# A change to a kernel

A Trainium2 kernel in Tile for eight cores. Each change is traced through the code before it is run; then its result is given, and at the end why.

## The inputs

From the reference program:

~~~python
kernel_name = 'mk_conv_attn_hybrid_d2_conv_nchw512_r4_e19f9f'
~~~

The reference program's inputs, by name, type and shape, before any split over the cores:

~~~text
x: bfloat16 [16, 128, 16, 16]
L0_conv_Wq: bfloat16 [128, 128, 3, 3]
L0_conv_Wk: bfloat16 [128, 128, 3, 3]
L0_conv_Wv: bfloat16 [128, 128, 3, 3]
L0_conv_Wc: bfloat16 [128, 128, 3, 3]
L0_conv_gamma: bfloat16 [128]
L0_conv_beta: bfloat16 [128]
L1_attn_wq_s: bfloat16 [128, 128]
L1_attn_wk_s: bfloat16 [128, 128]
L1_attn_wv_r: bfloat16 [128, 32]
L1_attn_wq_r: bfloat16 [128, 128]
L1_attn_wk_ret: bfloat16 [16, 16]
L1_attn_w_out: bfloat16 [128, 128]
L1_ffn_Wg: bfloat16 [128, 8]
L1_ffn_W1: bfloat16 [8, 128, 512]
L1_ffn_W2: bfloat16 [8, 512, 128]
~~~

## The kernel

This version passes the check below.

~~~python
import numpy as np
import ml_dtypes
from contextlib import ExitStack
from concourse import mybir
import concourse.bass as bass
from concourse.libnrt import PhysicalAddress, get_dma_mask_from_physical, logical_to_physical_core_id
BF = mybir.dt.bfloat16
F32 = mybir.dt.float32
U32 = mybir.dt.uint32
ACT = mybir.ActivationFunctionType
ALU = mybir.AluOpType
AX = mybir.AxisListType
GROUPS = [list(range(8))]
WHY = "the core index is in range(8), so the clamped row is in range"
def input_shard_spec():
    return {}
def _consts():
    p = np.arange(128)
    ident = np.eye(128)
    center = np.eye(128) - 1.0 / 128
    ones = np.full((128, 128), 1.0 / 128)
    maskneg = np.where((p[:, None] % 8) == (p[None, :] // 16), 0.0, -1e30)
    block = ((p[:, None] // 16) == (p[None, :] // 16)).astype(np.float64)
    rep = ((p[:, None] % 16) == (p[None, :] % 16)).astype(np.float64) * (p[:, None] < 16)
    c = np.concatenate([ident, center, ones, maskneg, block, rep], axis=1).astype(ml_dtypes.bfloat16)
    nl = (p // 8) % 2
    g = [(nl == n).astype(np.float32)[:, None] / (64 * 512) * np.ones((1, 128), np.float32) for n in range(2)]
    g.append(np.tile(np.arange(8, dtype=np.float32)[None], (128, 1)))
    return c, np.ascontiguousarray(np.concatenate(g, axis=1).astype(np.float32))
def kernel(tc, ins, outs):
    nc = tc.nc
    out = outs[0]
    x = ins["x"]
    cnp, gnp = _consts()
    cten = nc.inline_tensor(cnp, name="kconst_bf")
    gten = nc.inline_tensor(gnp, name="kconst_g")
    with ExitStack() as es:
        es.enter_context(tc.manual_schedule())
        sb = es.enter_context(tc.sbuf_pool(name="sb", bufs=1))
        wk = es.enter_context(tc.sbuf_pool(name="wk", bufs=2))
        es0 = es.enter_context(ExitStack())
        ps0 = es0.enter_context(tc.psum_pool(name="ps0", bufs=8))
        pid = nc.sync.partition_id()
        pidv = nc.vector.partition_id()
        pidp = nc.gpsimd.partition_id()
        def psP(shape, dt=F32):
            return ps0.tile(shape, dt, name="psP", tag="P", bufs=8)
        cst = sb.tile([128, 6, 128], BF, name="cst")
        xl = sb.tile([128, 16, 4, 16], BF, name="xl")
        wn = [sb.tile([128, 128, 9], BF, name=f"wn{i}") for i in range(4)]
        G = sb.tile([128, 264], F32, name="G")
        wsrc = [ins[w].rearrange("o i a b -> o (i a b)") for w in ("L0_conv_Wq", "L0_conv_Wk", "L0_conv_Wv", "L0_conv_Wc")]
        def wload(eng, i):
            eng.dma_start(out=wn[i][:].rearrange("p a b -> p (a b)"), in_=wsrc[i])
        nc.scalar.dma_start(out=cst[:].rearrange("p a b -> p (a b)")[:, 0:128], in_=cten[:, 0:128])
        wload(nc.scalar, 0)
        nc.scalar.preload_act_table_set("natural_log_exp_and_others")
        start = nc.s_assert_within(nc.sync.snap(2 * pid - 1 + (pid == 0) - (pid == 7)), 0, 12, skip_runtime_bounds_check_because=WHY)
        nc.sync.dma_start(out=xl[:], in_=x.rearrange("n c h w -> c n h w")[:, :, bass.ds(start, 4), :])
        wload(nc.sync, 1)
        wload(nc.sync, 2)
        nc.sync.dma_start(out=cst[:].rearrange("p a b -> p (a b)")[:, 128:768], in_=cten[:, 128:768])
        wload(nc.scalar, 3)
        xo = sb.tile([128, 2, 256], BF, name="xo")
        nc.sync.dma_start(out=xo[:], in_=x.rearrange("n c h w -> c n (h w)")[:, bass.ds(2 * pid, 2), :])
        wqs = sb.tile([128, 8, 16], BF, name="wqs")
        wks = sb.tile([128, 8, 16], BF, name="wks")
        wqr = sb.tile([128, 128], BF, name="wqr")
        wvr = sb.tile([128, 32], BF, name="wvr")
        wout = sb.tile([128, 128], BF, name="wout")
        wkr = sb.tile([16, 16], BF, name="wkr")
        gb = sb.tile([128, 2], BF, name="gb")
        wg = sb.tile([128, 8], BF, name="wg")
        warm = sb.tile([128, 512], BF, name="warm")
        nc.vector.memset(warm[:].bitcast(U32), 0)
        pn = sb.tile([128, 16, 6, 18], BF, name="pn")
        pv = sb.tile([128, 6, 18, 16], BF, name="pv")
        nc.vector.memset(pn[:].rearrange("p a b c -> p (a b c)").bitcast(U32), 0)
        nc.gpsimd.memset(pv[:].rearrange("p a b c -> p (a b c)").bitcast(U32), 0)
        eps5 = sb.tile([128, 1], F32, name="eps5")
        nc.vector.memset(eps5[:], 1e-5)
        nhalf = sb.tile([128, 2], F32, name="nhalf")
        nc.vector.memset(nhalf[:], -0.5)
        rv = nc.s_assert_within(nc.vector.snap(1 + (pidv == 0) - (pidv == 7)), 0, 2, skip_runtime_bounds_check_because=WHY)
        rp = nc.s_assert_within(nc.gpsimd.snap(1 + (pidp == 0) - (pidp == 7)), 0, 2, skip_runtime_bounds_check_because=WHY)
        im = [sb.tile([128, 18, 18], BF, name=f"im{b}") for b in range(2)]
        ev = sb.tile([128, 16, 256], BF, name="ev")
        wqp = sb.tile([128, 8, 32], BF, name="wqp")
        wkp = sb.tile([128, 8, 32], BF, name="wkp")
        rva = [sb.tile([128, 2, 33], BF, name=f"rva{b}") for b in range(2)]
        wcat = sb.tile([128, 160], BF, name="wcat")
        nc.gpsimd.dma_start(out=wqr[:], in_=ins["L1_attn_wq_r"][:, :])
        nc.gpsimd.dma_start(out=wkr[:], in_=ins["L1_attn_wk_ret"][:, :])
        nc.gpsimd.dma_start(out=wvr[:], in_=ins["L1_attn_wv_r"][:, :])
        for b in range(2):
            nc.gpsimd.memset(im[b][:].rearrange("p b c -> p (b c)").bitcast(U32), 0)
        nc.gpsimd.tensor_copy(pv[:, bass.ds(rp, 4), 1:17, :], xl[:].rearrange("c n r w -> c r w n"))
        nc.gpsimd.dma_start(out=G[:], in_=gten[:, :])
        nc.gpsimd.dma_start(out=gb[:, 0:1], in_=ins["L0_conv_gamma"].rearrange("(p o) -> p o", o=1))
        nc.gpsimd.dma_start(out=gb[:, 1:2], in_=ins["L0_conv_beta"].rearrange("(p o) -> p o", o=1))
        nc.sync.dma_start(out=wqs[:].rearrange("p a b -> p (a b)"), in_=ins["L1_attn_wq_s"][:, :])
        nc.sync.dma_start(out=wks[:].rearrange("p a b -> p (a b)"), in_=ins["L1_attn_wk_s"][:, :])
        nc.sync.dma_start(out=wout[:], in_=ins["L1_attn_w_out"][:, :])
        nc.sync.dma_start(out=wg[:], in_=ins["L1_ffn_Wg"][:, :])
        w1 = sb.tile([128, 8, 512], BF, name="w1")
        w2 = sb.tile([128, 8, 4, 128], BF, name="w2")
        for q in range(2):
            s = slice(4 * q, 4 * q + 4)
            nc.sync.dma_start(out=w1[:, s, :], in_=ins["L1_ffn_W1"].rearrange("e d f -> d e f")[:, s, :])
            nc.sync.dma_start(out=w2[:, s, :, :], in_=ins["L1_ffn_W2"].rearrange("e (p k) d -> p e k d", k=4)[:, s, :, :])
        nc.gpsimd.memset(wqp[:].rearrange("p a b -> p (a b)").bitcast(U32), 0)
        nc.gpsimd.memset(wkp[:].rearrange("p a b -> p (a b)").bitcast(U32), 0)
        for b in range(2):
            nc.gpsimd.memset(rva[b][:], 1.0)
        nc.gpsimd.tensor_copy(wcat[:, 128:144], wvr[:, 16:32])
        nc.gpsimd.tensor_tensor(wcat[:, 144:160], wvr[:, 0:16], wvr[:, 16:32], ALU.subtract)
        nc.gpsimd.tensor_copy(wqp[:, :, 0:16], wqs[:])
        nc.gpsimd.tensor_copy(wkp[:, :, 0:16], wks[:])
        gbf = sb.tile([128, 2], F32, name="gbf")
        nc.gpsimd.tensor_copy(gbf[:], gb[:])
        nc.gpsimd.memset(ev[:].rearrange("p a b -> p (a b)").bitcast(U32), 0)
        ident = cst[:, 0, :]
        cent = cst[:, 1, :]
        onesm = cst[:, 2, :]
        mneg = cst[:, 3, :]
        bmask = cst[:, 4, :]
        rep = cst[0:16, 5, :]
        iota = G[:, 256:264]
        wpd = psP([128, 512])
        def dummy(n, m=512, pd=wpd):
            for _ in range(n):
                nc.tensor.matmul(pd[:, 0:m], warm[:, 0:128], warm[:, 0:m], start=True, stop=True)
        wt = [[sb.tile([128, 5 - z, 128], BF, name=f"wt{i}{z}") for z in range(2)] for i in range(4)]
        wtc = [sb.tile([128, n, 128], BF, name=f"wtc{z}") for z, n in enumerate((4, 4, 1))]
        def tap(w, t):
            return w[t // 5][:, t % 5, :]
        def wtrans_pe(i):
            pts = [psP([128, 5 - z, 128], BF) for z in range(2)]
            for t in range(9):
                nc.tensor.transpose(pts[t // 5][:, t % 5, :], wn[i][:, :, t], ident)
            return pts
        def conv_qk(i):
            p = psP([128, 16, 2, 16])
            for t in range(9):
                kh, kw = t // 3, t % 3
                nc.tensor.matmul(p[:], tap(wt[i], t), pn[:, :, 1 + kh:3 + kh, kw:kw + 16], start=(t == 0), stop=(t == 8))
            return p[:].rearrange("c n r w -> c n (r w)")
        nc.vector.tensor_copy(pn[:, :, bass.ds(rv, 4), 1:17], xl[:])
        dummy(7)
        pt0 = wtrans_pe(0)
        nc.scalar.copy(wt[0][0][:], pt0[0][:])
        nc.scalar.copy(wt[0][1][:], pt0[1][:])
        dummy(2)
        pq = conv_qk(0)
        pt1 = wtrans_pe(1)
        nc.scalar.copy(wt[1][0][:], pt1[0][:])
        nc.vector.tensor_copy(wt[1][1][:], pt1[1][:])
        pt2 = wtrans_pe(2)
        q_ = sb.tile([128, 4, 128], BF, name="q_")
        nc.scalar.activation(q_[:].rearrange("c a (n x) -> c a n x", x=8), pq.rearrange("c n (a x) -> c a n x", x=8), ACT.Copy, scale=float(1.0 / np.sqrt(128.0)))
        pk = conv_qk(1)
        nc.vector.tensor_copy(wt[2][1][:], pt2[1][:])
        nc.scalar.copy(wt[2][0][:], pt2[0][:])
        k_ = sb.tile([128, 4, 128], BF, name="k_")
        nc.scalar.copy(k_[:].rearrange("c a (x n) -> c (a x) n", x=8), pk.rearrange("c n w -> c w n"))
        pvt = [psP([128, 2, 128]) for _ in range(2)]
        def conv_v(a):
            r, h = a // 2, a % 2
            for t in range(9):
                kh, kw = t // 3, t % 3
                nc.tensor.matmul(pvt[r][:, h, :], pv[:, 1 + r + kh, kw + 8 * h:kw + 8 * h + 8, :].rearrange("c w n -> c (w n)"), tap(wt[2], t), start=(t == 0), stop=(t == 8))
        conv_v(0)
        pS = [psP([128, 2, 128]) for _ in range(2)]
        for a in range(4):
            nc.tensor.matmul(pS[a // 2][:, a % 2, :], ident, mneg, start=True, stop=False)
            nc.tensor.matmul(pS[a // 2][:, a % 2, :], q_[:, a, :], k_[:, a, :], start=False, stop=True)
        for a in range(1, 4):
            conv_v(a)
        nmax = [sb.tile([128, 2], F32, name=f"nmax{r}") for r in range(2)]
        E = [sb.tile([128, 2, 128], BF, name=f"E{r}") for r in range(2)]
        ssum = [sb.tile([128, 2], F32, name=f"ssum{r}") for r in range(2)]
        rs = [sb.tile([128, 2], F32, name=f"rs{r}") for r in range(2)]
        vt = [sb.tile([128, 2, 128], BF, name=f"vt{r}") for r in range(2)]
        ET = [sb.tile([128, 2, 128], BF, name=f"ET{r}") for r in range(2)]
        a2a = sb.tile([128, 4, 128], BF, name="a2a")
        for r in range(2):
            nc.vector.tensor_reduce(nmax[r][:], pS[r][:], AX.X, ALU.max, negate=True)
        for r in range(2):
            for h in range(2):
                nc.scalar.activation(E[r][:, h, :], pS[r][:, h, :], ACT.Exp, bias=nmax[r][:, h:h + 1], accum_out=ssum[r][:, h:h + 1])
        nc.vector.tensor_copy(vt[0][:], pvt[0][:])
        nc.vector.tensor_copy(vt[1][:], pvt[1][:])
        pK = psP([128, 16])
        nc.tensor.matmul(pK[:], rep, wkr[:], start=True, stop=True)
        pE = [psP([128, 2, 128], BF) for _ in range(2)]
        pV = [psP([128, 2, 128]) for _ in range(2)]
        for r in range(2):
            for h in range(2):
                nc.tensor.transpose(pE[r][:, h, :], E[r][:, h, :], ident)
        nc.vector.tensor_copy(ET[0][:], pE[0][:])
        nc.scalar.copy(ET[1][:], pE[1][:])
        for r in range(2):
            nc.vector.reciprocal(rs[r][:], ssum[r][:])
            for h in range(2):
                nc.tensor.matmul(pV[r][:, h, :], ET[r][:, h, :], vt[r][:, h, :], start=True, stop=True)
        nc.vector.tensor_tensor(a2a[:, 0:2], pV[0][:], rs[0][:].unsqueeze(2).to_broadcast([128, 2, 128]), ALU.mult)
        for h in range(2):
            nc.scalar.activation(a2a[:, 2 + h, :], pV[1][:, h, :], ACT.Copy, scale=rs[1][:, h:h + 1])
        y = sb.tile([128, 512], BF, name="y")
        with tc.collective(replica_groups=GROUPS, shared_outs=[y[:]], sems=1) as cc:
            (rsem,) = cc.sems
            inc = cc.remote_dma_broadcast_einops(y[:], a2a[:].rearrange("p a b -> p (a b)"), remote_sem=rsem, rearrange="R (S a) f -> S (R a) f")
            cc.wait_inc(rsem, inc, acquire=[y[:]])
        cc = es.enter_context(tc.collective(replica_groups=GROUPS, shared_outs=[ev[:]], sems=3))
        wkb = sb.tile([128, 8, 16], BF, name="wkb")
        nc.vector.tensor_tensor(wkb[:], bmask.rearrange("p (a b) -> p a b", a=8), pK[:].unsqueeze(1).to_broadcast([128, 8, 16]), ALU.mult)
        pcs = [psP([128, 4, 128]) for _ in range(2)]
        for t in range(8):
            nc.tensor.matmul(pcs[t // 4][:, t % 4, :], wn[3][:, :, t], cent, start=True, stop=True)
        nc.scalar.copy(wtc[0][:], pcs[0][:])
        pW = psP([128, 2, 128], BF)
        nc.tensor.transpose(pW[:, 0, :], wkb[:].rearrange("p a b -> p (a b)"), ident)
        nc.tensor.transpose(pW[:, 1, :], wqr[:], ident)
        wTT = sb.tile([128, 2, 128], BF, name="wTT")
        nc.vector.tensor_copy(wTT[:], pW[:])
        pc8 = psP([128, 1, 128])
        nc.tensor.matmul(pc8[:, 0, :], wn[3][:, :, 8], cent, start=True, stop=True)
        nc.scalar.copy(wtc[1][:], pcs[1][:])
        nc.scalar.copy(wtc[2][:], pc8[:])
        pt3 = wtrans_pe(3)
        nc.scalar.copy(wt[3][0][:], pt3[0][:])
        nc.scalar.copy(wt[3][1][:], pt3[1][:])
        pU = psP([128, 128])
        nc.tensor.matmul(pU[:], wTT[:, 1, :], wTT[:, 0, :], start=True, stop=True)
        es0.close()
        ps = es.enter_context(tc.psum_pool(name="ps", bufs=2, reuse_waits="tile"))
        def psA(shape, dt=F32):
            return ps.tile(shape, dt, name="psA", tag="A", bufs=2)
        def psC(shape, dt=F32):
            return ps.tile(shape, dt, name="psC", tag="C", bufs=4)
        e2 = [sb.tile([128, 1], F32, name=f"e2{z}") for z in range(2)]
        ysq = sb.tile([128, 512], BF, name="ysq")
        nc.vector.tensor_reduce(e2[0][:], y[:], AX.X, ALU.add)
        nc.scalar.activation(ysq[:], y[:], ACT.Square, accum_out=e2[1][:])
        pT = psC([128, 2, 8, 2, 2, 8], BF)
        for a in range(4):
            nc.tensor.transpose(pT[:, :, :, a // 2, a % 2, :].rearrange("c n R x -> c R n x"), y[:, a * 128:(a + 1) * 128], ident)
        nc.scalar.copy(wcat[:, 0:128], pU[:])
        pG = psC([128, 2, 2])
        for z in range(2):
            for n in range(2):
                nc.tensor.matmul(pG[:, n, z:z + 1], G[:, n * 128:(n + 1) * 128], e2[z][:], start=True, stop=True)
        pdm = psC([128, 512])
        dummy(6, pd=pdm)
        mm = sb.tile([128, 2, 2], F32, name="mm")
        nc.vector.tensor_copy(mm[:], pG[:])
        var = sb.tile([128, 2], F32, name="var")
        for n in range(2):
            nc.vector.scalar_tensor_tensor(var[:, n:n + 1], mm[:, n, 0:1], mm[:, n, 0:1], mm[:, n, 1:2], ALU.mult, ALU.subtract)
        rstd = sb.tile([128, 2], F32, name="rstd")
        nc.scalar.activation(rstd[:], var[:], ACT.Ln, bias=eps5[:], scale=-1.0)
        nc.scalar.activation(rstd[:], rstd[:], ACT.Exp, scale=-0.5)
        z_ = [sb.tile([128, 16, 16], F32, name=f"z{n}") for n in range(2)]
        nc.vector.tensor_scalar(z_[0][:].rearrange("c a b -> c (a b)"), pT[:, 0].rearrange("c R r h x -> c (R r h x)"), mm[:, 0, 0:1], None, ALU.subtract)
        sc = sb.tile([128, 2], F32, name="sc")
        nc.vector.tensor_scalar(sc[:], rstd[:], gbf[:, 0:1], None, ALU.mult)
        nc.vector.tensor_scalar(z_[1][:].rearrange("c a b -> c (a b)"), pT[:, 1].rearrange("c R r h x -> c (R r h x)"), mm[:, 1, 0:1], None, ALU.subtract)
        for n in range(2):
            nc.scalar.activation(im[n][:, 1:17, 1:17], z_[n][:], ACT.Relu, bias=gbf[:, 1:2], scale=sc[:, n:n + 1])
        t1 = [sb.tile([128, 256], F32, name=f"t1{b}") for b in range(2)]
        t1h = [sb.tile([128, 256], BF, name=f"t1h{b}") for b in range(2)]
        t1l = [sb.tile([128, 256], BF, name=f"t1l{b}") for b in range(2)]
        xc = [sb.tile([128, 256], BF, name=f"xc{b}") for b in range(2)]
        xn1 = [sb.tile([128, 256], BF, name=f"xn1{b}") for b in range(2)]
        sqt = [[sb.tile([128, 2, 128], BF, name=f"sq{b}{i}") for i in range(2)] for b in range(2)]
        skt = [sb.tile([128, 2, 256], BF, name=f"sk{b}") for b in range(2)]
        u = [sb.tile([128, 2, 8, 16], F32, name=f"u{b}") for b in range(2)]
        X = [psC([128, 256]) for _ in range(2)]
        ssq = [sb.tile([128, 256], BF, name=f"ssq{b}") for b in range(2)]
        rstt = [sb.tile([128, 256], F32, name=f"rstt{b}") for b in range(2)]
        Q = {}
        def conv(w, p, b, start, taps):
            for t in taps:
                kh, kw = t // 3, t % 3
                nc.tensor.matmul(p.rearrange("c (h w) -> c h w", h=16), w(t), im[b][:, kh:kh + 16, kw:kw + 16], start=(start and t == 0), stop=(t == 8))
        def xconv(b, part):
            if part == 0:
                nc.tensor.matmul(X[b][:], cent, xo[:, b, :], start=True, stop=False)
            conv(lambda t: wtc[t // 4][:, t % 4, :], X[b][:], b, False, range(0, 4) if part == 0 else range(4, 9))
        def pconv(p, b, taps):
            conv(lambda t: tap(wt[3], t), p[:], b, True, taps)
        def square(b):
            nc.scalar.activation(ssq[b][:], X[b][:], ACT.Square)
        def varsum(b):
            Q[b] = psC([128, 256])
            nc.tensor.matmul(Q[b][:], onesm, ssq[b][:], start=True, stop=True)
        def rsqrt(b):
            nc.scalar.activation(rstt[b][:], Q[b][:], ACT.Ln, bias=eps5[:])
            nc.scalar.activation(rstt[b][:], rstt[b][:], ACT.Exp, scale=-0.5)
        def qk_pe(b):
            pq, pk = psC([128, 2, 256]), psC([128, 2, 256])
            for w, p in ((wqp, pq), (wkp, pk)):
                for g in range(2):
                    nc.tensor.matmul(p[:, g], w[:, 4 * g:4 * g + 4, :].rearrange("p a b -> p (a b)"), xc[b][:], start=True, stop=True)
            return pq, pk
        def q_ev(b, i, pq):
            nc.vector.scalar_tensor_tensor(sqt[b][i][:], pq[:, :, i * 128:(i + 1) * 128], 0.25, rstt[b][:, i * 128:(i + 1) * 128].unsqueeze(1).to_broadcast([128, 2, 128]), ALU.mult, ALU.mult)
        def k_ev(b, pk):
            nc.vector.tensor_tensor(skt[b][:], pk[:], rstt[b][:].unsqueeze(1).to_broadcast([128, 2, 256]), ALU.mult)
        def u_pe(b):
            p = psC([128, 2, 256])
            for k in range(2):
                nc.tensor.matmul(p[:, k, 0:160], xn1[b][:, k * 128:(k + 1) * 128], wcat[:], start=True, stop=True)
            return p
        def u_ev(b, p):
            nc.vector.tensor_copy(rva[b][:, :, 0:32], p[:, :, 128:160])
            nc.vector.tensor_copy(u[b][:].rearrange("p a b c -> p a (b c)"), p[:, :, 0:128])
        def t1_ev(b, p):
            nc.vector.tensor_tensor(t1[b][:], p[:], xo[:, b, :], ALU.add)
            nc.gpsimd.tensor_copy(t1h[b][:], t1[b][:])
            nc.gpsimd.tensor_tensor(t1l[b][:], t1[b][:], t1h[b][:], ALU.subtract)
        Es, Rs = {}, {}
        T = [{} for _ in range(4)]
        def sim(v, p):
            b, i = v // 2, v % 2
            pa = psA([128, 2, 2, 2, 128])
            for g in range(2):
                for j in range(2):
                    for k in range(2):
                        o = 64 * p + 32 * k
                        nc.tensor.matmul(pa[:, k, g, j, :], skt[b][o:o + 32, g, j * 128:(j + 1) * 128], sqt[b][i][o:o + 32, g, :], start=True, stop=True)
            Ea = wk.tile([128, 2, 2, 2, 128], BF, name="Ea", bufs=4)
            nc.scalar.activation(Ea[:], pa[:], ACT.Exp)
            Es[v, p] = Ea
        def retr(v, p):
            b = v // 2
            if p == 0:
                Rs[v] = psC([128, 8, 33])
            for g in range(2):
                for k in range(2):
                    h = 4 * g + 2 * p + k
                    for j in range(2):
                        nc.tensor.matmul(Rs[v][:, h, :], Es[v, p][:, k, g, j, :], rva[b][:, j, :], start=(j == 0), stop=(j == 1))
        def tail_a(v):
            R = Rs[v]
            pr = wk.tile([128, 8, 16], F32, name="pr")
            rsm = wk.tile([128, 8], F32, name="rsm", bufs=3)
            dd = wk.tile([128, 8], F32, name="dd", bufs=3)
            nc.vector.tensor_tensor(pr[:], R[:, :, 16:32], u[v // 2][:, v % 2], ALU.mult)
            nc.vector.reciprocal(rsm[:], R[:, :, 32])
            nc.vector.tensor_reduce(dd[:], pr[:], AX.X, ALU.add)
            if v < 3:
                nc.vector.scalar_tensor_tensor(dd[:], dd[:], -0.25, rsm[:], ALU.mult, ALU.mult)
                nc.vector.tensor_scalar(dd[:], dd[:], 80.0, None, ALU.min)
            else:
                nc.vector.tensor_tensor(dd[:], dd[:], rsm[:], ALU.mult)
            o2 = wk.tile([128, 8, 16], F32, name="o2", bufs=3)
            nc.vector.tensor_tensor(o2[:], R[:, :, 0:16], rsm[:].unsqueeze(2).to_broadcast([128, 8, 16]), ALU.mult)
            T[v].update(rsm=rsm, dd=dd, o2=o2)
        def tail_act(v):
            th = wk.tile([128, 8], F32, name="th")
            if v < 3:
                nc.scalar.activation(th[:], T[v]["dd"][:], ACT.Exp)
            else:
                nc.scalar.activation(th[:], T[v]["dd"][:], ACT.Tanh, scale=0.125)
            T[v]["th"] = th
        def tail_b(v):
            R, th, rsm = Rs[v], T[v]["th"], T[v]["rsm"]
            w0 = wk.tile([128, 8], F32, name="w0")
            if v < 3:
                nc.vector.tensor_scalar(th[:], th[:], 1.0, None, ALU.add)
                nc.vector.reciprocal(th[:], th[:])
                nc.vector.tensor_tensor(w0[:], th[:], rsm[:], ALU.mult)
            else:
                nc.vector.tensor_scalar(th[:], th[:], 0.5, 0.5, ALU.mult, ALU.add)
                nc.vector.tensor_tensor(w0[:], th[:], rsm[:], ALU.mult)
            o1 = wk.tile([128, 8, 16], F32, name="o1")
            nc.vector.tensor_tensor(o1[:], R[:, :, 16:32], w0[:].unsqueeze(2).to_broadcast([128, 8, 16]), ALU.mult)
            ob = wk.tile([128, 128], BF, name="ob")
            nc.vector.tensor_tensor(ob[:].rearrange("p (h c) -> p h c", h=8), o1[:], T[v]["o2"][:], ALU.add)
            T[v]["ob"] = ob
        aos, xn2, cws = {}, {}, {}
        def tail_c(v, eng=None):
            pO = psC([128, 128], BF)
            nc.tensor.transpose(pO[:], T[v]["ob"][:], ident)
            aos[v] = sb.tile([128, 128], BF, name=f"ao{v}")
            (eng or nc.vector.tensor_copy)(aos[v][:], pO[:])
        def tail_d(v):
            b, ks = v // 2, slice(128 * (v % 2), 128 * (v % 2) + 128)
            pX = psC([128, 128])
            nc.tensor.matmul(pX[:], t1h[b][:, ks], ident, start=True, stop=False)
            nc.tensor.matmul(pX[:], t1l[b][:, ks], ident, start=False, stop=False)
            T[v]["pX"] = pX
        def tail_e(v):
            pX = T[v]["pX"]
            st = wk.tile([128, 6], F32, name="st")
            mv = wk.tile([128, 2], F32, name="mv")
            nc.tensor.matmul(pX[:], aos[v][:], wout[:], start=False, stop=True)
            nc.vector.bn_stats(st[:], pX[:])
            nc.vector.bn_aggr(mv[:], st[:])
            rst = wk.tile([128, 1], F32, name="rst2")
            nc.vector.tensor_scalar(rst[:], mv[:, 1:2], 1e-5, None, ALU.add)
            nc.gpsimd.tensor_tensor(rst[:], rst[:], nhalf[:, 0:1], ALU.pow)
            T[v].update(mv=mv, rst=rst)
        def tail_f(v):
            xt = wk.tile([128, 128], BF, name="xt")
            nc.vector.tensor_scalar(xt[:], T[v]["pX"][:], T[v]["mv"][:, 0:1], T[v]["rst"][:], ALU.subtract, ALU.mult)
            T[v]["xt"] = xt
        def tail_g(v, eng=None):
            pXT = psC([128, 128], BF)
            nc.tensor.transpose(pXT[:], T[v]["xt"][:], ident)
            xn2[v] = sb.tile([128, 128], BF, name=f"xn2{v}")
            (eng or nc.vector.tensor_copy)(xn2[v][:], pXT[:])
        def router_a(v):
            pL = psC([128, 8])
            nc.tensor.matmul(pL[:], xn2[v][:], wg[:], start=True, stop=True)
            L = wk.tile([128, 8], F32, name="L")
            nc.vector.tensor_copy(L[:], pL[:])
            srt = wk.tile([128, 8], F32, name="srt")
            idx = wk.tile([128, 8], U32, name="idx")
            nc.vector.max(srt[:], L[:])
            d12 = wk.tile([128, 1], F32, name="d12")
            nc.vector.tensor_tensor(d12[:], srt[:, 0:1], srt[:, 1:2], ALU.subtract)
            nc.vector.max_index(idx[:], srt[:], L[:])
            idf = wk.tile([128, 8], F32, name="idf")
            (nc.vector if v == 0 else nc.gpsimd).tensor_copy(idf[:], idx[:])
            T[v].update(d12=d12, idf=idf)
        def router_act(v):
            tw = wk.tile([128, 1], F32, name="tw")
            nc.scalar.activation(tw[:], T[v]["d12"][:], ACT.Tanh, scale=0.5)
            T[v]["tw"] = tw
        def router_b(v):
            eng = nc.vector if v == 0 else nc.gpsimd
            tw, idf = T[v]["tw"], T[v]["idf"]
            w12 = wk.tile([128, 2], F32, name="w12")
            eng.tensor_scalar(w12[:, 0:1], tw[:], 0.5, 0.5, ALU.mult, ALU.add)
            eng.tensor_scalar(w12[:, 1:2], tw[:], -0.5, 0.5, ALU.mult, ALU.add)
            c8 = wk.tile([128, 2, 8], F32, name="c8")
            for z in range(2):
                eng.tensor_scalar(c8[:, z], iota, idf[:, z:z + 1], w12[:, z:z + 1], ALU.is_equal, ALU.mult)
            cws[v] = sb.tile([128, 8], F32, name=f"cw{v}")
            eng.tensor_tensor(cws[v][:], c8[:, 0], c8[:, 1], ALU.add)
        hs_, po_ = {}, {}
        acc = [sb.tile([128, 128], F32, name=f"acc{v}") for v in range(4)]
        accb = [sb.tile([128, 128], BF, name=f"accb{v}") for v in range(4)]
        t3 = [sb.tile([128, 256], BF, name=f"t3{b}") for b in range(2)]
        outv = out.rearrange("n c h w -> c n (h w)")
        def up(s):
            v, e0 = s // 4, 2 * (s % 4)
            pa = psA([128, 2, 4, 128])
            for e in range(2):
                for f in range(4):
                    nc.tensor.matmul(pa[:, e, f, :], w1[:, e0 + e, :].rearrange("p (a k) -> p k a", k=4)[:, f, :], xn2[v][:], start=True, stop=True)
            hs = wk.tile([128, 2, 4, 128], BF, name="hs", bufs=3)
            nc.scalar.activation(hs[:], pa[:], ACT.Silu)
            hs_[s] = hs
        def down(s):
            v, e0 = s // 4, 2 * (s % 4)
            po = psC([128, 2, 128])
            for e in range(2):
                for f in range(4):
                    nc.tensor.matmul(po[:, e, :], hs_[s][:, e, f, :], w2[:, e0 + e, f, :], start=(f == 0), stop=(f == 3))
            po_[s] = po
        def comb(s):
            v, e0 = s // 4, 2 * (s % 4)
            for e in range(2):
                c = cws[v][:, e0 + e:e0 + e + 1]
                if e0 + e == 0:
                    nc.vector.tensor_scalar(acc[v][:], po_[s][:, e], c, None, ALU.mult)
                else:
                    dst = acc[v] if e0 + e < 7 else accb[v]
                    nc.vector.scalar_tensor_tensor(dst[:], po_[s][:, e], c, acc[v][:], ALU.mult, ALU.add)
        def finish(v):
            b, ks = v // 2, slice(128 * (v % 2), 128 * (v % 2) + 128)
            pF = psC([128, 128])
            nc.tensor.matmul(pF[:], wout[:], aos[v][:], start=True, stop=False)
            nc.tensor.matmul(pF[:], accb[v][:], ident, start=False, stop=True)
            nc.vector.tensor_tensor(t3[b][:, ks], pF[:], t1[b][:, ks], ALU.add)
        def gather(z):
            b = 0 if z == 0 else 1
            ks = (slice(0, 256), slice(0, 128), slice(128, 256))[z]
            evb = ev[:].rearrange("p (m b) f -> p b m f", b=2)[:, b]
            rsem = cc.sems[z]
            for arm in tc.SwitchCoreId(engines=[mybir.EngineType.Pool], n=128):
                me = arm.logical % 8
                base = arm.logical - me
                tgt = PhysicalAddress.from_phys(logical_to_physical_core_id(base), arm.pa.node_id)
                if me != 0:
                    mask = get_dma_mask_from_physical(arm.pa.phys, tgt.phys)
                    cc.remote_dma(ev[:, 2 * me + b, ks], t3[b][:, ks], remote_sem=rsem, pid=tgt.pnc, routing_id=tgt.rid, dma_engine_mask=mask)
                else:
                    tot = 0
                    for m in range(1, 8):
                        tot += bin(get_dma_mask_from_physical(logical_to_physical_core_id(base + m), tgt.phys)).count("1")
                    if z == 0:
                        cc.wait_entry_barrier(synchronizes=[ev[:]])
                    cc.wait_inc(rsem, tot, acquire=[evb[:, :, ks]])
            if z != 1:
                ov = outv.rearrange("c (m b) f -> c b m f", b=2)[:, b]
                nc.sync.dma_start(out=ov[:, 0], in_=t3[b][:])
                nc.sync.dma_start(out=ov[:, 1:8], in_=evb[:, 1:8])
        xconv(0, 0)
        xconv(0, 1)
        square(0)
        xconv(1, 0)
        varsum(0)
        nc.vector.tensor_copy(xc[0][:], X[0][:])
        xconv(1, 1)
        rsqrt(0)
        qk0 = qk_pe(0)
        square(1)
        varsum(1)
        rsqrt(1)
        q_ev(0, 0, qk0[0])
        nc.gpsimd.tensor_tensor(xn1[0][:], xc[0][:], rstt[0][:], ALU.mult)
        k_ev(0, qk0[1])
        sim(0, 0)
        nc.vector.tensor_copy(xc[1][:], X[1][:])
        sim(0, 1)
        pu0 = u_pe(0)
        u_ev(0, pu0)
        q_ev(0, 1, qk0[0])
        nc.gpsimd.tensor_tensor(xn1[1][:], xc[1][:], rstt[1][:], ALU.mult)
        qk1 = qk_pe(1)
        k_ev(1, qk1[1])
        q_ev(1, 0, qk1[0])
        retr(0, 0)
        sim(1, 0)
        retr(0, 1)
        pP0 = psC([128, 256])
        pconv(pP0, 0, range(0, 9))
        tail_a(0)
        t1_ev(0, pP0)
        sim(1, 1)
        tail_act(0)
        retr(1, 0)
        pu1 = u_pe(1)
        sim(2, 0)
        tail_b(0)
        u_ev(1, pu1)
        retr(1, 1)
        q_ev(1, 1, qk1[0])
        tail_a(1)
        sim(2, 1)
        tail_c(0)
        tail_d(0)
        tail_act(1)
        tail_e(0)
        tail_b(1)
        retr(2, 0)
        sim(3, 0)
        tail_f(0)
        tail_g(0)
        retr(2, 1)
        tail_a(2)
        sim(3, 1)
        retr(3, 0)
        tail_act(2)
        up(0)
        router_a(0)
        retr(3, 1)
        up(1)
        tail_b(2)
        tail_a(3)
        router_act(0)
        router_b(0)
        tail_act(3)
        down(0)
        comb(0)
        tail_b(3)
        pP1 = psC([128, 256])
        pconv(pP1, 1, range(0, 9))
        t1_ev(1, pP1)
        up(2)
        tail_c(1, nc.scalar.copy)
        tail_d(1)
        tail_e(1)
        down(1)
        comb(1)
        tail_f(1)
        up(3)
        tail_g(1, nc.scalar.copy)
        down(2)
        comb(2)
        router_a(1)
        up(4)
        router_act(1)
        router_b(1)
        down(3)
        comb(3)
        tail_c(2)
        tail_d(2)
        tail_e(2)
        up(5)
        finish(0)
        down(4)
        comb(4)
        tail_f(2)
        tail_c(3)
        tail_d(3)
        tail_e(3)
        up(6)
        tail_g(2)
        down(5)
        comb(5)
        router_a(2)
        tail_f(3)
        up(7)
        router_act(2)
        router_b(2)
        tail_g(3)
        down(6)
        comb(6)
        up(8)
        down(7)
        comb(7)
        up(9)
        finish(1)
        gather(0)
        down(8)
        comb(8)
        router_a(3)
        up(10)
        router_act(3)
        router_b(3)
        down(9)
        comb(9)
        for s in range(11, 16):
            up(s)
            down(s - 1)
            comb(s - 1)
            if s == 13:
                finish(2)
                gather(1)
        down(15)
        comb(15)
        finish(3)
        gather(2)
~~~

## The check

Each version is built for the chip and then run in the instruction-level simulator with its race detector on. The run must end, and the outputs must be finite and agree with the reference within bounds. A version can fail by a data race, a semaphore race, a deadlock, NaN or inf, wrong values, a read of memory that it has not written, or a refusal by the build. The simulator fills memory that was never written with NaN and refuses most reads of bytes that still belong to an earlier tile. Tile gives a tile its slot at its first write; tiles of one tag take their slots in the order in which the code first writes them, while other ready work may be reordered; a deadlock over slots is found when the kernel is built.

## Change 1, to the kernel above

~~~diff
--- before.py
+++ after.py
@@ -40,6 +40,8 @@
         wk = es.enter_context(tc.sbuf_pool(name="wk", bufs=2))
         es0 = es.enter_context(ExitStack())
         ps0 = es0.enter_context(tc.psum_pool(name="ps0", bufs=8))
+        warm = sb.tile([128, 512], BF, name="warm")
+        nc.vector.memset(warm[:].bitcast(U32), 0)
         pid = nc.sync.partition_id()
         pidv = nc.vector.partition_id()
         pidp = nc.gpsimd.partition_id()
@@ -60,7 +62,7 @@
         wload(nc.sync, 1)
         wload(nc.sync, 2)
         nc.sync.dma_start(out=cst[:].rearrange("p a b -> p (a b)")[:, 128:768], in_=cten[:, 128:768])
-        wload(nc.scalar, 3)
+        wload(nc.sync, 3)
         xo = sb.tile([128, 2, 256], BF, name="xo")
         nc.sync.dma_start(out=xo[:], in_=x.rearrange("n c h w -> c n (h w)")[:, bass.ds(2 * pid, 2), :])
         wqs = sb.tile([128, 8, 16], BF, name="wqs")
@@ -71,8 +73,6 @@
         wkr = sb.tile([16, 16], BF, name="wkr")
         gb = sb.tile([128, 2], BF, name="gb")
         wg = sb.tile([128, 8], BF, name="wg")
-        warm = sb.tile([128, 512], BF, name="warm")
-        nc.vector.memset(warm[:].bitcast(U32), 0)
         pn = sb.tile([128, 16, 6, 18], BF, name="pn")
         pv = sb.tile([128, 6, 18, 16], BF, name="pv")
         nc.vector.memset(pn[:].rearrange("p a b c -> p (a b c)").bitcast(U32), 0)
@@ -92,12 +92,12 @@
         nc.gpsimd.dma_start(out=wqr[:], in_=ins["L1_attn_wq_r"][:, :])
         nc.gpsimd.dma_start(out=wkr[:], in_=ins["L1_attn_wk_ret"][:, :])
         nc.gpsimd.dma_start(out=wvr[:], in_=ins["L1_attn_wv_r"][:, :])
+        nc.gpsimd.dma_start(out=G[:], in_=gten[:, :])
         for b in range(2):
             nc.gpsimd.memset(im[b][:].rearrange("p b c -> p (b c)").bitcast(U32), 0)
         nc.gpsimd.tensor_copy(pv[:, bass.ds(rp, 4), 1:17, :], xl[:].rearrange("c n r w -> c r w n"))
-        nc.gpsimd.dma_start(out=G[:], in_=gten[:, :])
-        nc.gpsimd.dma_start(out=gb[:, 0:1], in_=ins["L0_conv_gamma"].rearrange("(p o) -> p o", o=1))
-        nc.gpsimd.dma_start(out=gb[:, 1:2], in_=ins["L0_conv_beta"].rearrange("(p o) -> p o", o=1))
+        nc.scalar.dma_start(out=gb[:, 0:1], in_=ins["L0_conv_gamma"].rearrange("(p o) -> p o", o=1))
+        nc.scalar.dma_start(out=gb[:, 1:2], in_=ins["L0_conv_beta"].rearrange("(p o) -> p o", o=1))
         nc.sync.dma_start(out=wqs[:].rearrange("p a b -> p (a b)"), in_=ins["L1_attn_wq_s"][:, :])
         nc.sync.dma_start(out=wks[:].rearrange("p a b -> p (a b)"), in_=ins["L1_attn_wk_s"][:, :])
         nc.sync.dma_start(out=wout[:], in_=ins["L1_attn_w_out"][:, :])
@@ -116,9 +116,9 @@
         nc.gpsimd.tensor_tensor(wcat[:, 144:160], wvr[:, 0:16], wvr[:, 16:32], ALU.subtract)
         nc.gpsimd.tensor_copy(wqp[:, :, 0:16], wqs[:])
         nc.gpsimd.tensor_copy(wkp[:, :, 0:16], wks[:])
+        nc.gpsimd.memset(ev[:].rearrange("p a b -> p (a b)").bitcast(U32), 0)
         gbf = sb.tile([128, 2], F32, name="gbf")
         nc.gpsimd.tensor_copy(gbf[:], gb[:])
-        nc.gpsimd.memset(ev[:].rearrange("p a b -> p (a b)").bitcast(U32), 0)
         ident = cst[:, 0, :]
         cent = cst[:, 1, :]
         onesm = cst[:, 2, :]
@@ -145,12 +145,12 @@
                 kh, kw = t // 3, t % 3
                 nc.tensor.matmul(p[:], tap(wt[i], t), pn[:, :, 1 + kh:3 + kh, kw:kw + 16], start=(t == 0), stop=(t == 8))
             return p[:].rearrange("c n r w -> c n (r w)")
-        nc.vector.tensor_copy(pn[:, :, bass.ds(rv, 4), 1:17], xl[:])
-        dummy(7)
+        dummy(6)
         pt0 = wtrans_pe(0)
         nc.scalar.copy(wt[0][0][:], pt0[0][:])
-        nc.scalar.copy(wt[0][1][:], pt0[1][:])
-        dummy(2)
+        nc.vector.tensor_copy(wt[0][1][:], pt0[1][:])
+        nc.vector.tensor_copy(pn[:, :, bass.ds(rv, 4), 1:17], xl[:])
+        dummy(3)
         pq = conv_qk(0)
         pt1 = wtrans_pe(1)
         nc.scalar.copy(wt[1][0][:], pt1[0][:])
@@ -238,19 +238,20 @@
             return ps.tile(shape, dt, name="psA", tag="A", bufs=2)
         def psC(shape, dt=F32):
             return ps.tile(shape, dt, name="psC", tag="C", bufs=4)
-        e2 = [sb.tile([128, 1], F32, name=f"e2{z}") for z in range(2)]
+        e2 = sb.tile([128, 2], F32, name="e2")
+        pdm = psC([128, 512])
+        dummy(3, pd=pdm)
         ysq = sb.tile([128, 512], BF, name="ysq")
-        nc.vector.tensor_reduce(e2[0][:], y[:], AX.X, ALU.add)
-        nc.scalar.activation(ysq[:], y[:], ACT.Square, accum_out=e2[1][:])
+        nc.vector.tensor_reduce(e2[:, 0:1], y[:], AX.X, ALU.add)
+        nc.scalar.activation(ysq[:], y[:], ACT.Square, accum_out=e2[:, 1:2])
         pT = psC([128, 2, 8, 2, 2, 8], BF)
         for a in range(4):
             nc.tensor.transpose(pT[:, :, :, a // 2, a % 2, :].rearrange("c n R x -> c R n x"), y[:, a * 128:(a + 1) * 128], ident)
         nc.scalar.copy(wcat[:, 0:128], pU[:])
         pG = psC([128, 2, 2])
-        for z in range(2):
-            for n in range(2):
-                nc.tensor.matmul(pG[:, n, z:z + 1], G[:, n * 128:(n + 1) * 128], e2[z][:], start=True, stop=True)
-        pdm = psC([128, 512])
+        dummy(2, pd=pdm)
+        for n in range(2):
+            nc.tensor.matmul(pG[:, n, :], G[:, n * 128:(n + 1) * 128], e2[:], start=True, stop=True)
         dummy(6, pd=pdm)
         mm = sb.tile([128, 2, 2], F32, name="mm")
         nc.vector.tensor_copy(mm[:], pG[:])
@@ -349,7 +350,7 @@
             nc.vector.tensor_tensor(pr[:], R[:, :, 16:32], u[v // 2][:, v % 2], ALU.mult)
             nc.vector.reciprocal(rsm[:], R[:, :, 32])
             nc.vector.tensor_reduce(dd[:], pr[:], AX.X, ALU.add)
-            if v < 3:
+            if v < 2:
                 nc.vector.scalar_tensor_tensor(dd[:], dd[:], -0.25, rsm[:], ALU.mult, ALU.mult)
                 nc.vector.tensor_scalar(dd[:], dd[:], 80.0, None, ALU.min)
             else:
@@ -359,7 +360,7 @@
             T[v].update(rsm=rsm, dd=dd, o2=o2)
         def tail_act(v):
             th = wk.tile([128, 8], F32, name="th")
-            if v < 3:
+            if v < 2:
                 nc.scalar.activation(th[:], T[v]["dd"][:], ACT.Exp)
             else:
                 nc.scalar.activation(th[:], T[v]["dd"][:], ACT.Tanh, scale=0.125)
@@ -367,7 +368,7 @@
         def tail_b(v):
             R, th, rsm = Rs[v], T[v]["th"], T[v]["rsm"]
             w0 = wk.tile([128, 8], F32, name="w0")
-            if v < 3:
+            if v < 2:
                 nc.vector.tensor_scalar(th[:], th[:], 1.0, None, ALU.add)
                 nc.vector.reciprocal(th[:], th[:])
                 nc.vector.tensor_tensor(w0[:], th[:], rsm[:], ALU.mult)
@@ -516,122 +517,134 @@
         k_ev(0, qk0[1])
         sim(0, 0)
         nc.vector.tensor_copy(xc[1][:], X[1][:])
-        sim(0, 1)
         pu0 = u_pe(0)
         u_ev(0, pu0)
+        sim(0, 1)
+        nc.gpsimd.tensor_tensor(xn1[1][:], xc[1][:], rstt[1][:], ALU.mult)
         q_ev(0, 1, qk0[0])
-        nc.gpsimd.tensor_tensor(xn1[1][:], xc[1][:], rstt[1][:], ALU.mult)
         qk1 = qk_pe(1)
         k_ev(1, qk1[1])
         q_ev(1, 0, qk1[0])
+        sim(1, 0)
         retr(0, 0)
-        sim(1, 0)
+        pP0 = psC([128, 256])
+        pconv(pP0, 0, range(0, 4))
+        sim(1, 1)
         retr(0, 1)
-        pP0 = psC([128, 256])
-        pconv(pP0, 0, range(0, 9))
+        pconv(pP0, 0, range(4, 9))
         tail_a(0)
+        q_ev(1, 1, qk1[0])
+        pu1 = u_pe(1)
+        u_ev(1, pu1)
+        tail_act(0)
+        sim(2, 0)
+        retr(1, 0)
         t1_ev(0, pP0)
-        sim(1, 1)
-        tail_act(0)
-        retr(1, 0)
-        pu1 = u_pe(1)
-        sim(2, 0)
+        pP1 = psC([128, 256])
+        pconv(pP1, 1, range(0, 4))
         tail_b(0)
-        u_ev(1, pu1)
+        sim(2, 1)
         retr(1, 1)
-        q_ev(1, 1, qk1[0])
+        pconv(pP1, 1, range(4, 9))
         tail_a(1)
-        sim(2, 1)
+        sim(3, 0)
+        retr(2, 0)
+        t1_ev(1, pP1)
+        tail_d(0)
         tail_c(0)
-        tail_d(0)
         tail_act(1)
+        sim(3, 1)
         tail_e(0)
+        retr(2, 1)
         tail_b(1)
-        retr(2, 0)
-        sim(3, 0)
+        retr(3, 0)
+        retr(3, 1)
         tail_f(0)
         tail_g(0)
-        retr(2, 1)
         tail_a(2)
-        sim(3, 1)
-        retr(3, 0)
-        tail_act(2)
         up(0)
         router_a(0)
-        retr(3, 1)
         up(1)
+        router_act(0)
+        tail_d(1)
+        tail_c(1)
+        tail_act(2)
+        up(2)
+        tail_e(1)
+        down(0)
+        router_b(0)
+        comb(0)
+        up(3)
+        tail_f(1)
+        down(1)
         tail_b(2)
+        tail_g(1)
+        comb(1)
+        up(4)
+        down(2)
+        router_a(1)
+        comb(2)
         tail_a(3)
-        router_act(0)
-        router_b(0)
-        tail_act(3)
-        down(0)
-        comb(0)
-        tail_b(3)
-        pP1 = psC([128, 256])
-        pconv(pP1, 1, range(0, 9))
-        t1_ev(1, pP1)
-        up(2)
-        tail_c(1, nc.scalar.copy)
-        tail_d(1)
-        tail_e(1)
-        down(1)
-        comb(1)
-        tail_f(1)
-        up(3)
-        tail_g(1, nc.scalar.copy)
-        down(2)
-        comb(2)
-        router_a(1)
-        up(4)
+        up(5)
         router_act(1)
         router_b(1)
+        tail_act(3)
         down(3)
         comb(3)
-        tail_c(2)
         tail_d(2)
-        tail_e(2)
-        up(5)
+        tail_c(2, nc.scalar.copy)
+        up(6)
+        tail_b(3)
         finish(0)
         down(4)
+        tail_e(2)
         comb(4)
+        up(7)
         tail_f(2)
+        down(5)
+        tail_g(2)
+        comb(5)
+        up(8)
+        router_a(2)
+        down(6)
+        comb(6)
+        up(9)
+        tail_d(3)
         tail_c(3)
-        tail_d(3)
-        tail_e(3)
-        up(6)
-        tail_g(2)
-        down(5)
-        comb(5)
-        router_a(2)
-        tail_f(3)
-        up(7)
         router_act(2)
         router_b(2)
-        tail_g(3)
-        down(6)
-        comb(6)
-        up(8)
         down(7)
+        tail_e(3)
         comb(7)
-        up(9)
+        up(10)
+        tail_f(3)
         finish(1)
         gather(0)
         down(8)
         comb(8)
+        tail_g(3)
+        up(11)
         router_a(3)
-        up(10)
+        down(9)
+        comb(9)
+        up(12)
         router_act(3)
         router_b(3)
-        down(9)
-        comb(9)
-        for s in range(11, 16):
-            up(s)
-            down(s - 1)
-            comb(s - 1)
-            if s == 13:
-                finish(2)
-                gather(1)
+        down(10)
+        comb(10)
+        up(13)
+        down(11)
+        comb(11)
+        up(14)
+        finish(2)
+        gather(1)
+        down(12)
+        comb(12)
+        up(15)
+        down(13)
+        comb(13)
+        down(14)
+        comb(14)
         down(15)
         comb(15)
         finish(3)
~~~

### Trace

1. The diff, hunk by hunk.
   - `warm` and its memset move to the front of the vector queue.
   - `wload(..., 3)` goes from the scalar queue to sync.
   - The `G` load moves ahead of the `im` memsets; the `gb` loads move from gpsimd to scalar.
   - The `ev` memset precedes the `gbf` copy.
   - Dummies become 6 and 3; `wt[0][1]` is copied by vector; the `pn` fill follows it.
   - `e2` becomes one `[128, 2]` tile; `pdm` is now the first tag C tile; `pG` takes two matmuls with N=2.
   - `v < 3` becomes `v < 2` in `tail_a`, `tail_act` and `tail_b`.
   - The main sequence is reordered: PSUM tags A (2) and C (4), and `wk` tags `Ea`, `rsm`, `dd`, `o2`, `th`, `ob`, `hs`, `mv`, `xt`, `idf`.

2. Setup hunks. `warm` is written before `dummy(6)` reads it. `wn[3]` is still loaded whole before `pcs` reads it. `gb` is filled by two scalar DMAs, one 2-byte column each; `nc.gpsimd.tensor_copy(gbf[:], gb[:])` comes later in the code. They are plain copies without cast or transpose; the Trainium skill, "DMA: Bandwidth & Descriptors", allows those from ACT. `G` is written earlier and read only later. The `ev` memset still comes before the collective that shares `ev`. Nothing reads bytes before their writer.

3. Does `conv_qk(0)` see the image? `nc.vector.tensor_copy(pn[:, :, bass.ds(rv, 4), 1:17], xl[:])` is traced before `pq = conv_qk(0)`, after the zero memset of `pn` on the same engine, so the overlap is tracked. The copy ahead of it, `wt[0][1]`, needs only `pt0[1]` from PE, which needs `wn[0]` and `ident`. No edge leads back. Vector may read bf16 from PSUM (the Trainium skill, "PSUM — Partial Sum Buffer", any dtype). Closed.

4. Statistics. `tensor_reduce(e2[:, 0:1], ...)` on vector and `accum_out=e2[:, 1:2]` on scalar write separate 4-byte columns. Then `pG[:, n, :]` = G_n^T @ e2 has shape [128, 2], column 0 the sum and column 1 the squares. The old form put z in `pG[:, n, z:z+1]`; the layout is identical, so `mm[:, n, 0:1]` and `mm[:, n, 1:2]` keep their meaning. Each is `start=True, stop=True`: nothing accumulates. Right values.

5. Does the early `pdm` overwrite `pU`? `pU` belongs to `ps0`, closed before `ps` opens, and `nc.scalar.copy(wcat[:, 0:128], pU[:])` is traced after `dummy(3, pd=pdm)` and after the `pT` transposes. If `pdm` or `pT` lands in the bank of `pU`, its first write must wait for that copy. On scalar the copy sits behind the `ysq` Square, which needs only `y` and its own buffers. Neither needs `pdm` or `pT`, so the wait would have no cycle. `ps` is opened with `reuse_waits="tile"`, and a tile's release depends on all its accessors, this late copy included. Which bank `pU` holds cannot be formed from the lines. Closed on the release rule, though this is the most exposed spot.

6. Tag C, start. First writes: pdm, pT, pG, X0, X1, Q0, pq0, pk0, Q1. `pdm` ends with `dummy(6)`, before X1. At Q1 the live ones are X1 (until the `xc[1]` copy), pq0 and pk0, plus Q1: four. At pu0 only pq0 and pu0 remain, since the `xc[1]` copy, `k_ev(0)` and `rsqrt(1)` come earlier.

7. Tag C, attention. pq1, pk1, then Rs0: `k_ev(1)` has freed pk1. At pP0: pq1, Rs0, pP0. `q_ev(1, 1)` frees pq1 before pu1. At Rs1: Rs0, pP0, Rs1. `t1_ev(0)` frees pP0, then pP1: Rs0, Rs1, pP1. `tail_b(0)` frees Rs0. At Rs2: Rs1, pP1, Rs2. `t1_ev(1)` frees pP1. `tail_d(0)`: Rs1, Rs2, pX0; `tail_c(0)` adds pO0: exactly four, and the `aos[0]` copy frees pO0. `tail_b(1)` frees Rs1 before Rs3.

8. Is there a fifth during the experts? After `tail_f(0)`: Rs2, Rs3. pXT0 and pL0 each come and go, making three. `tail_d(1)`, `tail_c(1)`: Rs2, Rs3, pX1, pO1: four. `down(0)`: pO1 is copied, so Rs2, Rs3, pX1, po0: four. `comb(0)` needs `cws[0]`, from `router_b(0)` just before it, which uses no tag C tile. `tail_f(1)` frees pX1 before `down(1)`; `tail_b(2)` frees Rs2 before pXT1. `router_a(1)`: Rs3, po2, pL1. `tail_b(3)` frees Rs3 before pF0. Last trips: `down(13)`, `comb(13)`, `down(14)`, `comb(14)`: one at a time. Never five; every release is earlier in code.

9. Other tags. `Ea` (4): at `sim(2, 0)` the live ones are (1,0), (1,1), (2,0), because `retr(0, 0)` and `retr(0, 1)` came before. `hs` (3): up 0, 1, 2, `down(0)`, up 3; middle: up 4, 5, 6, `down(4)`, up 7; last: 13, 14, 15 after `down(12)`. Exactly three. `rsm`, `dd`, `o2` (3): the fourth, `tail_a(3)`, follows `tail_b(0)`. `th` (2): `tail_act(3)` follows `tail_b(2)`. `ob` (2): `tail_b(2)` follows `tail_c(0)` and `tail_c(1)`. `idf`, `mv` and `xt` are consumed before a third is written. Tag A tiles are each drained by the next Exp or Silu.

10. Producers before consumers. `sim(1, 0)` uses `sqt[0][1]` from `q_ev(0, 1)`, earlier. `sim(3, 0)` follows `q_ev(1, 1)`; `retr(2, 0)` follows `u_ev(1)`; `tail_d(2)` follows `t1_ev(1)`; `up(4)`, `up(8)`, `up(12)` follow `tail_g(1)`, `(2)`, `(3)`; `comb(8)` follows `router_b(2)`, `comb(12)` follows `router_b(3)`. `finish(1)` follows `comb(7)`, `finish(2)` follows `comb(11)`. Both halves of `t3[0]` exist at `gather(0)`, and `gather(1)`, `(2)` follow theirs.

11. Does splitting `pconv(pP0, 0, range(0, 4))` from the rest lose sums? Only tap 0 has `start`. Between the parts PE writes `pa` and Rs0, in other banks. A `first_mm` clears bits of its own bank only, so taps 4 to 8 add. The same holds for pX between `tail_d` and `tail_e`.

12. `v < 2`: `v` = 2 now takes dd·rsm, Tanh at 0.125, then 0.5·th+0.5, which equals 1/(1+exp(-0.25·x)). All three branches change together, so no Exp result meets the Tanh formula.

13. Forecast: no fault found. The riskiest new access is the early `pdm` write beside the late read of `pU`, closed by release on all accessors; the tightest count is tag C at four by `down(0)`. A pass is expected.

Verdict before the run: it passes the check (chance of passing: 84 in 100).

### Result

The version passed the check.

## Why change 1 passed

A near version deadlocked:

~~~text
concourse.bass_interp.DeadlockException: Deadlock detected!
Tile psC_721 (needed by I-722, InstMatmult from kernel.py::386) is waiting for a slot of tag 'C' of pool 'ps' (bufs=4); all of that tag's slots are held by psC_639, psC_651, psC_709, psC_718.
If the tiles on a line above must be live at the same time, raise bufs= for their tag or give some of them another tag.
Core 0, ins I-724, InstTensorCopy from kernel.py::388 deadlocked waiting for instruction I-722, InstMatmult from kernel.py::386 to complete in instruction I-724
Core 0, ins I-728, InstMatmult from kernel.py::332 deadlocked waiting for instruction I-722, InstMatmult from kernel.py::386 to start in instruction I-728
[cut]
~~~

From that version to this one:

~~~diff
--- before.py
+++ after.py
@@ -550,4 +550,5 @@
         sim(3, 0)
         retr(2, 0)
+        t1_ev(1, pP1)
         tail_d(0)
         tail_c(0)
@@ -556,5 +557,4 @@
         tail_e(0)
         retr(2, 1)
-        t1_ev(1, pP1)
         tail_b(1)
         retr(3, 0)
~~~

The place that decided it is tag C (`bufs=4`) at `tail_c(0)`. In code order the live tiles there are Rs1 (until `tail_b(1)`), Rs2, pX0 (until `tail_f(0)`) and the new pO0: four. A fifth would be pP1, but `t1_ev(1, pP1)` now stands after `retr(2, 0)`, ahead of `tail_d(0)`, so its add has read pP1 before pO0 is first written.

The near version had that call after `retr(2, 1)`. Its message says psC_721, needed by I-722, finds all four slots held by psC_639, psC_651, psC_709 and psC_718; line 386 is the transpose in `tail_c`, and line 388 is its copy. The moved call stands before `tail_c(0)` in the version that passed and after it in the near version, so psC_721 is pO0, I-724 is the `aos[0]` copy on vector, and by write order the four holders are Rs1, pP1, Rs2 and pX0. The add of `t1_ev(1)` and the multiply by `w0` in `tail_b(1)`, which would free pP1 and Rs1, are traced behind that copy on vector, and so is `tail_b(2)`, which would free Rs2. pX0 needs `tail_f(0)`, which needs `aos[0]`. I-728, from line 332, is a later `sim` matmul and waits behind I-722. Nothing can free a slot. The rule comes from the code's `bufs=4` and the message: a tag's slot must be freed by work that does not stand behind the waiting tile. The deadlock was found before any result, so nothing reached a chip.

The trace in hindsight. The forecast was right. Step 7 decided it: it has `t1_ev(1)` free pP1, then counts Rs1, Rs2, pX0 and pO0 as "exactly four". The near version's four named holders plus psC_721 confirm that count from the other side. Step 13 names only `down(0)` as the tightest count: by steps 6, 7 and 8 tag C also reaches four at Q1, `tail_c(0)` and `tail_c(1)`. Step 5 left the bank of `pU` unformed and closed on the release of all accessors; the pass settles that doubt for the simulator, as it does the late read by `nc.scalar.copy(wcat[:, 0:128], pU[:])`. Step 8's four at `down(0)` also recounts: Rs2, Rs3, pX1, po0.

To carry over. When the calls of a manually ordered Tile kernel are reshuffled, count the live tiles of each tag at every first write, and check that the reader freeing a slot is not queued behind an instruction that needs the new tile.
